# A change to a kernel

A Trainium2 kernel in raw Bass. Each change is traced through the code before it is run; then its result is given, and at the end why.

## The inputs

From the reference program:

~~~python
kernel_name = 'mk_seq_preln_d2_jaxref_r8_1499e8'
~~~

The reference program's inputs, by name, type and shape:

~~~text
L0_attn_hidden_states: float32 [4, 1024, 128]
L0_attn_wq: float32 [128, 128]
L0_attn_bq: float32 [128]
L0_attn_wk: float32 [128, 128]
L0_attn_bk: float32 [128]
L0_attn_wv: float32 [128, 128]
L0_attn_bv: float32 [128]
L0_attn_wo: float32 [128, 128]
L0_attn_bo: float32 [128]
L0_attn_wfq: float32 [128, 128]
L0_attn_bfq: float32 [128]
L0_attn_wfg: float32 [128, 128]
L0_attn_bfg: float32 [128]
L0_attn_up: float32 [16, 1, 8]
L0_attn_uz: float32 [16, 1, 8]
L0_ffn_gate_w: float32 [64, 128]
L0_ffn_gate_b: float32 [64]
L0_ffn_w1: float32 [64, 88, 128]
L0_ffn_w2: float32 [64, 128, 88]
L0_ffn_w3: float32 [64, 88, 128]
L0_ffn_ws1: float32 [176, 128]
L0_ffn_ws2: float32 [128, 176]
L0_ffn_ws3: float32 [176, 128]
L1_attn_ln1_g: float32 [128]
L1_attn_ln1_b: float32 [128]
L1_attn_wq: float32 [128, 128]
L1_attn_wk: float32 [128, 128]
L1_attn_wv: float32 [128, 128]
L1_attn_wo: float32 [128, 128]
L1_attn_bo: float32 [128]
L1_attn_ln2_g: float32 [128]
L1_attn_ln2_b: float32 [128]
L1_attn_w_ff1: float32 [128, 512]
L1_attn_b_ff1: float32 [512]
L1_attn_w_ff2: float32 [512, 128]
L1_attn_b_ff2: float32 [128]
L1_attn_w_d: float32 [128, 128]
L1_attn_b_d: float32 [128]
L1_ffn_router_w: float32 [8, 128]
L1_ffn_gate_w: float32 [8, 128, 256]
L1_ffn_gate_b: float32 [8, 256]
L1_ffn_up_w: float32 [8, 128, 256]
L1_ffn_up_b: float32 [8, 256]
L1_ffn_down_w: float32 [8, 256, 128]
L1_ffn_down_b: float32 [8, 128]
~~~

## The kernel

This version passes the check below. Parts that the changes do not touch are left out, as marked.

~~~python
from contextlib import ExitStack
import concourse.bass as bass
from concourse import mybir
F32 = mybir.dt.float32
F32R = mybir.dt.float32r
BF16 = mybir.dt.bfloat16
I32 = mybir.dt.int32
U32 = mybir.dt.uint32
ALU = mybir.AluOpType
ACT = mybir.ActivationFunctionType
X_AXIS = mybir.AxisListType.X
P = 128
D = 128
B, S = 4, 1024
NT = B * S // P
TB = S // P
H0, DH0 = 16, 8
GH = 4
NG = H0 // GH
R = 32
EPS = 1e-5
START = 1
def stand_alone(eng):
    eng.nop(nofuse=True)
class Steps:
    def __init__(self, eng, sem, base=0, alone=False):
        self.eng, self.sem, self.base, self.alone, self.n = eng, sem, base, alone, 0
    def done(self, ins):
        ins.then_inc(self.sem, 1)
        self.n += 1
    def settle(self):
        self.eng.wait_ge(self.sem, self.base + self.n)
        if self.alone:
            stand_alone(self.eng)
    def do(self, ins):
        self.done(ins)
        self.settle()
def project_batches(nc, t, sem, ps):
    ctx = ExitStack()
    with ctx:
        def sb(name, shape, dt=F32):
            return ctx.enter_context(nc.sbuf_tensor(name, shape, dt))
# ... lines 43 to 49 left out
        mv = sb("mv", [P, TB, 2])
# ... lines 51 to 53 left out
        xT = sb("xT", [P, S])
# ... lines 55 to 62 left out
        X, qkv, gco = t["X"], t["qkv"], t["gco"]
        loaded, own, rst, trd, act, pe = (sem(n) for n in (
# ... lines 65 to 85 left out
        DVE_STEPS = TB + 11
        ACT_STEPS = 2 + 1 + 2 + 1
        PE_STEPS = 5
# ... lines 89 to 136 left out
        def _(a):
            a.wait_ge(loaded, N_LOADED)
            with a.Fori(0, B) as b:
# ... lines 140 to 142 left out
                for c in range(2):
                    a.wait_ge(pe, b * PE_STEPS + 2)
                    s.done(a.activation(qT[:, c * 512:(c + 1) * 512], ps[2 + c][:], ACT.Identity,
                                        bias=cols[:, 0:1]))
                a.wait_ge(pe, b * PE_STEPS + 4)
                a.wait_ge(own, 3 + b * DVE_STEPS + TB + 5)
                for c in range(2):
                    s.done(a.activation(cT[:, c * 512:(c + 1) * 512], ps[2 + c][:], ACT.Tanh,
                                        bias=cbias[:, 1:2]))
# ... lines 152 to 186 left out
def attend(nc, t, sem, ps):
    ctx = ExitStack()
    with ctx:
        def sb(name, shape, dt=F32):
            return ctx.enter_context(nc.sbuf_tensor(name, shape, dt))
# ... lines 192 to 203 left out
        mx, rowmax = sb("mx", [P, TB, GH, 2]), sb("rowmax", [P, TB, GH])
# ... lines 205 to 225 left out
        FIRST = sorted(halves(0, "Q", 0) + halves(0, "K", 0) + maxima(0.1, 0) + halves(5.2, "Q", 1)
# ... lines 227 to 240 left out
        NF, NE = len(FIRST), len(batch_events(False))
        NFD, NED = by_dve(FIRST), by_dve(batch_events(False))
        assert NE % NB == 0
        class Events:
# ... lines 245 to 250 left out
            def bank(self, n):
# ... lines 252 to 255 left out
        def _(sp):
# ... lines 257 to 260 left out
            rows = t["ybuf"].rearrange("(p n) d -> p (n d)", p=P)
# ... lines 262 to 269 left out
        def _(pool):
# ... lines 271 to 286 left out
            def build(b, u):
# ... lines 288 to 291 left out
                part = lambda w: qkv[:, tiles, w * D + g * R:w * D + (g + 1) * R]\
# ... lines 293 to 329 left out
        def _(e):
            def turned(b, kind, u, c):
                return START + (b * NG + u) * 4 + (2 if kind == "K" else 0) + c + 1
            def event(b, ev, n):
                _, kind, u, at = ev.events[n]
                bank = ev.bank(n)
# ... lines 336 to 405 left out
            first = Events(FIRST)
# ... lines 407 to 412 left out
        def _(a):
            def operands(b, ev, n):
                _, kind, u, c = ev.events[n]
                bank, half = ev.bank(n), slice(c * 512, (c + 1) * 512)
# ... lines 417 to 442 left out
            first = Events(FIRST)
# ... lines 444 to 450 left out
        def _(dve):
# ... lines 452 to 454 left out
            def event(b, ev, n):
                _, kind, u, at = ev.events[n]
                bank = ev.bank(n)
# ... lines 458 to 489 left out
            first = Events(FIRST)
# ... lines 491 to 495 left out
CH = 4
NC = NT // CH
E0, K0, CAP, I0 = 64, 6, 64, 88
SI = 2 * I0
ROW = 2 * D
N_TOK = B * S
# ... lines 502 to 507 left out
    s.do(dve.scalar_tensor_tensor(out=tmp[:, 0, :], in0=tmp[:, 0, :], scalar=0.25, in1=tmp[:, 0, :],
                                  op0=ALU.mult, op1=ALU.mult))
    s.do(dve.tensor_tensor(mv[:, 1, :], tmp[:, 0, :], tmp[:, 1, :], ALU.add))
STATS_STEPS = 7
def output_projection(nc, t, sem, ps):
    ctx = ExitStack()
    with ctx:
        def sb(name, shape, dt=F32):
            return ctx.enter_context(nc.sbuf_tensor(name, shape, dt))
# ... lines 517 to 520 left out
        X, att, mv = t["X"], t["att"], t["mv"]
        loaded, biased, taken, turned, turned_sb, proj, added, own, varr = (sem("p3_" + n) for n in (
# ... lines 523 to 557 left out
                        last = e.transpose(ps[i][:, k * P:(k + 1) * P], ctile[:, i, k, :], t["ident"][:])
# ... lines 559 to 580 left out
def gate_and_shared(nc, t, sem, ps):
    ctx = ExitStack()
    with ctx:
        def sb(name, shape, dt=F32):
            return ctx.enter_context(nc.sbuf_tensor(name, shape, dt))
# ... lines 586 to 591 left out
        mx, den = sb("gmx", [P, 2, CH]), sb("gden", [P, 2, CH])
        sc = sb("gsc", [P, CH, E0])
        sel, rep, mask = sb("sel", [P, CH, E0]), sb("rep", [P, CH, E0]), sb("mask", [P, CH, E0])
# ... lines 595 to 598 left out
        hid = sb("hid", [I0, 2, 2 * CH * P])
        X, mv, keys = t["X"], t["mv"], t["keys"]
        (loaded, norm, turned, turned_sb, up, sil, hrd, down, gat, ex, own, kt, stored, ysum) = (
            sem("p4_" + n) for n in ("loaded", "x_normed", "turned", "turned_copied", "up_done", "silu_done",
                                     "hidden_ready", "down_done", "gate_done", "exp_done", "dve_steps",
                                     "keys_turned", "rows_stored", "z_added"))
        block = ctx.enter_context(nc.Block())
        rows = t["rows"].rearrange("(c k p) r -> c p k r", k=CH, p=P)
        DVE_STEPS = 9 + 3 * CH
        FIRST = 2
# ... lines 609 to 623 left out
        def _(a):
            with a.Fori(0, NC // 2) as c2:
                for i in range(2):
# ... lines 627 to 633 left out
                    a.activation(silu[:], t["bank23"][0:I0, :], ACT.Silu).then_inc(sil, 1)
        @block.tensor
        def _(e):
            e.wait_ge(loaded, 16 * 6)
            with e.Fori(0, NC // 2) as c2:
                for i in range(2):
# ... lines 640 to 643 left out
                    last.then_inc(turned, 1)
# ... lines 645 to 662 left out
                    last.then_inc(down, 1)
                    e.wait_ge(own, FIRST + (c + 1) * DVE_STEPS)
# ... lines 665 to 669 left out
        def _(dve):
            dve.wait_ge(loaded, 16 * 6)
# ... lines 672 to 680 left out
            with dve.Fori(0, NC // 2) as c2:
                for i in range(2):
                    c = 2 * c2 + i
                    s = Steps(dve, own, FIRST + c * DVE_STEPS, alone=True)
                    dve.wait_ge(stored, START + 16 * c)
# ... lines 686 to 688 left out
                    bc = lambda ap: ap.unsqueeze(2).broadcast_to([P, CH, E0])
# ... lines 690 to 692 left out
                    dve.wait_ge(sil, c + 1)
                    dve.tensor_tensor(hid[:, i, :], silu[:], t["bank45"][0:I0, :], ALU.mult).then_inc(hrd, 1)
                    dve.wait_ge(ex, c + 1)
# ... lines 696 to 714 left out
                    dve.wait_ge(down, c + 1)
                    xc = X[:, bass.ds(c * CH, CH), :]
                    dve.tensor_tensor(xc, xc, ps[6][:].rearrange("p (k d) -> p k d", k=CH),
                                      ALU.add).then_inc(ysum, 1)
                    dve.wait_ge(kt, START + c + 1)
                    dve.tensor_copy(keys[:, bass.ds(c * CH * P, CH * P)], ps[7][0:E0, :]).then_inc(t["keys_in"], 1)
            dve.wait_ge(t["keys_in"], NC)
def pick_slots(nc, t, sem, ps):
    ctx = ExitStack()
    with ctx:
        def sb(name, shape, dt=F32):
            return ctx.enter_context(nc.sbuf_tensor(name, shape, dt))
# ... lines 727 to 729 left out
        first = sb("firstk", [P, CAP])
# ... lines 731 to 734 left out
        own, turned = sem("p5_dve_steps"), sem("p5_turned")
        block = ctx.enter_context(nc.Block())
        @block.vector
        def _(dve):
# ... lines 739 to 750 left out
            dve.wait_ge(turned, 1)
# ... lines 752 to 759 left out
        def _(e):
            e.wait_ge(own, t["pick_steps"] - 5)
            e.transpose(ps[0][0:CAP, 0:E0], found[:], t["ident"][0:E0, 0:E0]).then_inc(turned, 1)
def routed_experts(nc, t, sem, ps):
    ctx = ExitStack()
    with ctx:
        def sb(name, shape, dt=F32):
            return ctx.enter_context(nc.sbuf_tensor(name, shape, dt))
        GT = 4
        NGR = E0 // 2 // GT
        EG = 2 * GT
# ... lines 771 to 777 left out
        xT = sb("xgT", [P, GT * P])
        silu = sb("silu5", [I0, GT * P])
        hid = sb("hid5", [I0, GT * P])
        sr = sb("scorerank", [P, GT, 2])
        dst = sb("dstf", [P, GT])
        wl, ixr, gth, turned, turned_sb, up, sil, hrd, down, own, sct, yrd = (sem("p6_" + n) for n in (
# ... lines 784 to 786 left out
        DVE_STEPS = EG + 4
        tok, full, gidx = t["tok"], t["full"], t["gidx"]
        @block.sync
        def _(sp):
            for counter in (down, yrd, hrd):
                sp.sem_inc(counter, START)
            with sp.Fori(0, NGR // 2) as g2:
                for i in range(2):
                    g = 2 * g2 + i
                    sp.wait_ge(down, START + g)
                    sp.dma_start(w1[:, i, :], t["w1T"][:, bass.ds(g * EG * I0, EG * I0)]).then_inc(wl, 16)
                    sp.dma_start(w3[:, i, :], t["w3T"][:, bass.ds(g * EG * I0, EG * I0)]).then_inc(wl, 16)
                    sp.dma_start(w2[:, i, :], t["w2T"][:, bass.ds(g * EG * D, EG * D)]).then_inc(wl, 16)
        @block.gpsimd
        def _(pool):
# ... lines 802 to 809 left out
            with pool.Fori(0, NGR // 2) as g2:
                for i in range(2):
# ... lines 812 to 814 left out
                    pool.tensor_copy(sidx[i][:], gidx[:, bass.ds(g * GT, GT)]).then_inc(ixr, 1)
# ... lines 816 to 827 left out
        def _(a):
            with a.Fori(0, NGR // 2) as g2:
                for i in range(2):
                    g = 2 * g2 + i
                    a.wait_ge(turned, g + 1)
                    a.activation(xT[:], ps[0][:], ACT.Copy).then_inc(turned_sb, 1)
                    a.wait_ge(up, g + 1)
                    a.activation(silu[:], ps[1][0:I0, :], ACT.Silu).then_inc(sil, 1)
        @block.tensor
        def _(e):
            with e.Fori(0, NGR // 2) as g2:
                for i in range(2):
# ... lines 840 to 843 left out
                    last.then_inc(turned, 1)
# ... lines 845 to 859 left out
                    last.then_inc(down, 1)
        @block.vector
        def _(dve):
            with dve.Fori(0, NGR // 2) as g2:
                for i in range(2):
# ... lines 865 to 883 left out
                    dve.wait_ge(sil, g + 1)
                    dve.tensor_tensor(hid[:], silu[:], ps[2][0:I0, :], ALU.mult).then_inc(hrd, 1)
                    dve.wait_ge(down, START + g + 1)
                    dve.tensor_tensor(yo[i][:], ps[3][:].rearrange("p (k d) -> p k d", k=GT),
                                      sr[:, :, 0].unsqueeze(2).broadcast_to([P, GT, D]),
                                      ALU.mult).then_inc(yrd, 1)
H1, DH1 = 4, 32
FF = 4 * D
E1, F1 = 8, 256
KSCALE = DH1 ** -0.25
def rstd_of(pool, t, own, steps, ready):
    pool.wait_ge(own, steps)
    pool.tensor_tensor(t["mv"][:, 1, :], t["mv"][:, 1, :], t["neg_half"][:, 0:NT], ALU.pow).then_inc(ready, 1)
def normalise_chunk(dve, out, src, mv, c):
    for k in range(CH):
        tile = c * CH + k
        last = dve.tensor_scalar(out[:, k, :], src[:, tile, :], mv[:, 0, bass.ds(tile, 1)],
                                 mv[:, 1, bass.ds(tile, 1)], ALU.subtract, ALU.mult)
    return last
def combine(nc, t, sem, ps):
    ctx = ExitStack()
    with ctx:
        def sb(name, shape, dt=F32):
            return ctx.enter_context(nc.sbuf_tensor(name, shape, dt))
# ... lines 908 to 910 left out
        X, XO, mv = t["X"], t["XO"], t["mv"]
        ld, summed, added, stat, own, var1, nrm = (sem("p7_" + n) for n in (
# ... lines 913 to 916 left out
        def _(sp):
            for counter in (summed,):
                sp.sem_inc(counter, START)
            with sp.Fori(0, NC // 2) as c2:
                for i in range(2):
                    c = 2 * c2 + i
                    sp.wait_ge(summed, START + c)
                    sp.dma_start(yk[:, i, :, :], y[c]).then_inc(ld, 16)
# ... lines 925 to 930 left out
        def _(dve):
            with dve.Fori(0, NC // 2) as c2:
                for i in range(2):
                    c = 2 * c2 + i
                    dve.wait_ge(ld, (c + 1) * 16)
# ... lines 936 to 941 left out
                    dve.tensor_tensor(xc, xc, ysum[:], ALU.add).then_inc(added, 1)
                    dve.wait_ge(added, c + 1)
                    for k in range(CH):
                        dve.bn_stats(stats[:, c * CH + k, :], X[:, c * CH + k, :]).then_inc(stat, 1)
# ... lines 946 to 948 left out
            with dve.Fori(0, NC) as c:
                normalise_chunk(dve, XO[:, bass.ds(c * CH, CH), :], X, mv, c).then_inc(nrm, 1)
                dve.wait_ge(nrm, c + 1)
# ... lines 952 to 955 left out
def linear_attention(nc, t, sem, ps):
    ctx = ExitStack()
    with ctx:
        def sb(name, shape, dt=F32):
            return ctx.enter_context(nc.sbuf_tensor(name, shape, dt))
        CB = TB // CH
# ... lines 962 to 975 left out
        XO, mv = t["XO"], t["mv"]
        ld, own, nrm, act, pe, biased, stat, rst, own2 = (sem("p8_" + n) for n in (
# ... lines 978 to 980 left out
        DVE_STEPS, ACT_STEPS, PE_STEPS = 6 * CB + 5 + 2, 4 * CB + 1 + 2, 4 * CB + 4
        @block.sync
        def _(sp):
            for dst, n in ((wk[:], "l1_wk"), (wqv[:, 0:D], "l1_wq"), (wqv[:, D:2 * D], "l1_wv"),
                           (wo[:], "l1_wo"), (block32[:], "block32")):
                sp.dma_start(dst, t[n]).then_inc(ld, 16)
            sp.dma_start(bo[:], t["l1_bo"].partition_broadcast(P)).then_inc(ld, 16)
            for i, n in enumerate(("ln1_g", "ln1_b")):
                sp.dma_start(lncol[:, i:i + 1], t[n].rearrange("(p a) -> p a", a=1)).then_inc(ld, 16)
        LOADED = 16 * 8
        @block.gpsimd
        def _(pool):
            pool.wait_ge(ld, LOADED)
            with pool.Fori(0, B) as b:
                pool.wait_ge(nrm, (b + 1) * CB)
# ... lines 996 to 1001 left out
        def _(e):
            e.wait_ge(ld, LOADED)
            with e.Fori(0, B) as b:
                a0, d0 = b * ACT_STEPS, b * DVE_STEPS
                for c in range(CB):
                    e.wait_ge(nrm, b * CB + c + 1)
# ... lines 1008 to 1041 left out
                e.wait_ge(own, d0 + DVE_STEPS)
        @block.scalar
        def _(a):
            a.wait_ge(ld, LOADED)
# ... lines 1046 to 1069 left out
        def _(dve):
            dve.wait_ge(ld, LOADED)
            with dve.Fori(0, B) as b:
                a0, p0 = b * ACT_STEPS, b * PE_STEPS
                s = Steps(dve, own, b * DVE_STEPS)
                for c in range(CB):
                    normalise_chunk(dve, h[:, c, :, :], XO, mv, b * CB + c).then_inc(nrm, 1)
                for c in range(CB):
# ... lines 1078 to 1083 left out
                    for j in range(2):
                        v = ps[2 + j][:].rearrange("p (k w h d) -> p k w h d", k=2, w=2, h=H1)
                        for k in range(2):
                            m = qm[:, (2 * j + k) * H1:(2 * j + k + 1) * H1]
                            last = dve.tensor_tensor(
                                qs[:, 2 * j + k, :].rearrange("p (h d) -> p h d", h=H1), v[:, k, 0, :, :],
                                m.unsqueeze(2).broadcast_to([P, H1, DH1]), ALU.subtract)
# ... lines 1091 to 1095 left out
                    s.done(dve.tensor_tensor(qs[:].rearrange("p k (h d) -> p (k h) d", h=H1), q4,
                                             qd[:].unsqueeze(2).broadcast_to([P, CH * H1, DH1]), ALU.mult))
# ... lines 1098 to 1101 left out
                s.do(dve.tensor_scalar(km[:, 1:2], km[:, 0:1], -KSCALE, None, ALU.mult))
# ... lines 1103 to 1106 left out
                s.do(dve.scalar_tensor_tensor(out=cmat[:], in0=ps[5][:, 0:D], scalar=krec[:],
                                              in1=block32[:], op0=ALU.mult, op1=ALU.mult))
                dve.wait_ge(pe, p0 + 4 * CB + 4)
                dve.wait_ge(biased, b + 1)
                for c in range(CB):
                    xc = XO[:, bass.ds(b * TB + c * CH, CH), :]
                    s.done(dve.tensor_tensor(xc, xc, ps[6 + c][:].rearrange("p (k d) -> p k d", k=CH),
                                             ALU.add))
# ... lines 1115 to 1117 left out
                assert s.n == DVE_STEPS, (s.n, DVE_STEPS)
            dve.wait_ge(stat, NT)
            finish_stats(dve, Steps(dve, own2), stats, mv, tmp, NT)
def feed_forward(nc, t, sem, ps):
    ctx = ExitStack()
    with ctx:
        def sb(name, shape, dt=F32):
            return ctx.enter_context(nc.sbuf_tensor(name, shape, dt))
        NF = FF // P
        wf1, wf2, wd = sb("wf1", [P, FF]), sb("wf2", [P, NF, D]), sb("wd", [P, D])
        lncol, bf1 = sb("ln2col", [P, 2]), sb("bf1", [P, NF])
        bf2, bd = sb("bf2", [P, D]), sb("bd", [P, D])
        h, hT = sb("h2", [P, 2, CH, D]), sb("h2T", [P, CH * P])
        f = sb("f2", [P, NF, CH * P])
        y, yT = sb("y2", [P, CH, D]), sb("y2T", [P, CH * P])
        yb = sb("yb2", [P, 2, CH, D])
        stats, tmp = sb("stats9", [P, NT, 6]), sb("tmp9", [P, 2, NT])
        X, XO, mv = t["X"], t["XO"], t["mv"]
        ld, nrm, turned, hts, f1, gl, f2, ysum, yturned, yts, d1, xs, stat, own, rst, yb_r, xb_r = (
            sem("p9_" + n) for n in (
                "loaded", "normed", "turned", "turned_copied", "ff1_done", "gelu_done", "ff2_done",
                "y_summed", "y_turned", "y_copied", "wd_done", "x_added", "stats", "dve_steps",
                "rstd_ready", "y_biased", "x_biased"))
        block = ctx.enter_context(nc.Block())
        @block.sync
        def _(sp):
            for counter in (ysum, yts, xs, gl, f2, turned, yturned):
                sp.sem_inc(counter, START)
            for dst, n in ((wf1[:], "w_ff1"), (wd[:], "w_d")):
                sp.dma_start(dst, t[n]).then_inc(ld, 16)
            sp.dma_start(wf2[:], t["w_ff2"].rearrange("(f p) d -> p f d", p=P)).then_inc(ld, 16)
            sp.dma_start(bf1[:], t["b_ff1"]).then_inc(ld, 16)
            sp.dma_start(bf2[:], t["b_ff2"].partition_broadcast(P)).then_inc(ld, 16)
# ... lines 1151 to 1156 stand in the diff
            pool.wait_ge(ld, LOADED)
            with pool.Fori(0, NC // 2) as c2:
                for i in range(2):
                    c = 2 * c2 + i
                    cs = bass.ds(c * CH, CH)
                    pool.wait_ge(ysum, START + c)
                    pool.tensor_tensor(yb[:, i, :, :], XO[:, cs, :],
# ... lines 1164 to 1169 stand in the diff
        def _(e):
            e.wait_ge(ld, LOADED)
            def back(c):
                e.wait_ge(gl, START + (c + 1) * NF)
                e.wait_ge(ysum, START + c)
                for k in range(CH):
                    for n in range(NF):
                        last = e.matmul(ps[5][:, k * D:(k + 1) * D], f[:, n, k * P:(k + 1) * P], wf2[:, n, :],
                                        start=(n == 0), stop=(n == NF - 1))
                last.then_inc(f2, 1)
                e.wait_ge(ysum, START + c + 1)
                e.wait_ge(yts, START + c)
                for k in range(CH):
                    last = e.transpose(ps[6][:, k * P:(k + 1) * P], y[:, k, :], t["ident"][:])
                last.then_inc(yturned, 1)
                e.wait_ge(yts, START + c + 1)
# ... lines 1186 to 1190 left out
            with e.Fori(0, NC // 2) as c2:
                for i in range(2):
                    c = 2 * c2 + i
                    e.wait_ge(nrm, c + 1)
                    for k in range(CH):
                        last = e.transpose(ps[0][:, k * P:(k + 1) * P], h[:, i, k, :], t["ident"][:])
                    last.then_inc(turned, 1)
                    e.wait_ge(hts, c + 1)
                    for n in range(NF):
                        e.wait_ge(gl, START + c * NF + n)
# ... lines 1201 to 1204 left out
        def _(a):
            a.wait_ge(ld, LOADED)
            with a.Fori(0, NC) as c:
                a.wait_ge(turned, START + c + 1)
                a.activation(hT[:], ps[0][:], ACT.Identity, bias=lncol[:, 1:2],
                             scale=lncol[:, 0:1]).then_inc(hts, 1)
                a.wait_ge(f2, START + c)
                for n in range(NF):
                    a.wait_ge(f1, c * NF + n + 1)
                    a.activation(f[:, n, :], ps[1 + n][:], ACT.Gelu_apprx_tanh,
                                 bias=bf1[:, n:n + 1]).then_inc(gl, 1)
                a.wait_ge(yturned, START + c + 1)
                a.activation(yT[:], ps[6][:], ACT.Copy).then_inc(yts, 1)
        @block.vector
        def _(dve):
            with dve.Fori(0, NC // 2) as c2:
                for i in range(2):
                    c = 2 * c2 + i
                    dve.wait_ge(turned, START + c)
                    normalise_chunk(dve, h[:, i, :, :], XO, mv, c).then_inc(nrm, 1)
                    dve.wait_ge(f2, START + c + 1)
                    dve.wait_ge(yb_r, c + 1)
                    dve.wait_ge(yturned, START + c)
                    dve.tensor_tensor(y[:], ps[5][:].rearrange("p (k d) -> p k d", k=CH), yb[:, i, :, :],
                                      ALU.add).then_inc(ysum, 1)
                    dve.wait_ge(d1, c + 1)
                    dve.wait_ge(xb_r, c + 1)
                    xc = X[:, bass.ds(c * CH, CH), :]
                    dve.tensor_tensor(xc, xc, ps[7][:].rearrange("p (k d) -> p k d", k=CH),
                                      ALU.add).then_inc(xs, 1)
                    dve.wait_ge(xs, START + c + 1)
                    for k in range(CH):
# ... lines 1237 to 1408 stand in the diff
            return c.enter_context(nc.sbuf_tensor(name, shape, dt))
        def sem(name):
            return ctx.enter_context(nc.semaphore(name))
        psum = ctx.enter_context(nc.psum_tensor("psum", [P, 4096], F32))
        ps = [psum[:, i * 512:(i + 1) * 512] for i in range(8)]
        t["tp"] = t["bank01"] = psum[:, 0:1024]
        t["bank23"], t["bank45"], t["tp2"] = psum[:, 1024:2048], psum[:, 2048:3072], psum[:, 3072:4096]
        t["scores"] = psum[:, 0:2048].rearrange("p (a b c) -> p a b c", a=2, b=2)
        ident = sb("ident", [P, P])
        t["X"] = sb("X", [P, NT, D])
        t["mv"] = sb("mv_all", [P, 2, NT])
        t["neg_half"] = sb("neg_half", [P, NT])
        t["stat_sem"], t["keys_in"] = sem("p3_stats"), sem("p4_keys_in")
        consts = sem("constants")
        with nc.Block() as block:
            @block.sync
            def _(sp):
                sp.dma_start(ident[:], t["ident"]).then_inc(consts, 16)
# ... lines 1427 to 1430 left out
        t["ident"] = ident
        with ExitStack() as c:
            t["qkv"] = sb("qkv", [P, NT, 3 * D], F32, c)
            t["att"] = t["qkv"][:, :, 0:D]
            with ExitStack() as c2:
                t["gco"] = sb("gco", [P, NT, 2, H0], F32, c2)
                project_batches(nc, t, sem, ps)
                attend(nc, t, sem, ps)
            output_projection(nc, t, sem, ps)
        with ExitStack() as c:
            for n, dt in (("slotv", F32), ("tok", F32), ("full", F32), ("gidx", I32)):
                t[n] = sb(n, [P, E0 // 2], dt, c)
            with ExitStack() as c2:
                t["keys"] = sb("keys", [E0, N_TOK], F32, c2)
                gate_and_shared(nc, t, sem, ps)
                pick_slots(nc, t, sem, ps)
            routed_experts(nc, t, sem, ps)
# ... lines 1448 to 1453 stand in the diff
    u = np.arange(S, dtype=np.float64) - S // 2
    u2_low = np.mod(u * u, 128)
    one = np.ones(S)
    krows = np.stack([u * u - u2_low, u2_low, u * u - u2_low, u2_low, u, u, -one, -one], -1)
    part = np.arange(P)
    return {
        "ident": np.eye(P, dtype=np.float32),
        "kconst": np.ascontiguousarray(krows.reshape(TB, P, 8).transpose(1, 0, 2).astype(np.float32)),
        "hmask": (part[:, None] // DH0 == np.arange(H0)[None]).astype(np.float32),
        "block32": (part[:, None] // DH1 == part[None] // DH1).astype(np.float32),
        "tokv": (N_TOK - P * np.arange(NT)[None] - part[:, None]).astype(np.float32),
    }
def kernel(**inputs):
    import numpy as np
    import concourse.bacc as bacc
    from concourse.bass_utils import run_bass_kernel_spmd
# ... lines 1470 to 1490 left out
    for n in ("gate_b", "up_b"):
        arrays[n + "1"] = f1[n].reshape(E1 * F1 // P, P).T
# ... lines 1493 to 1496 left out
    t["rows"] = nc.dram_tensor("token_rows", (N_TOK, ROW), F32, kind="Internal").ap()
    t["ybuf"] = nc.dram_tensor("pick_rows", (N_TOK * K0, D), F32, kind="Internal").ap()
# ... lines 1499 to 1501 left out
~~~

## The check

Each version is built for the chip and then run in the instruction-level simulator with its race detector on. The run must end, and the outputs must be finite and agree with the reference within bounds. A version can fail by a data race, a semaphore race, a deadlock, NaN or inf, wrong values, a read of memory that it has not written, or a refusal by the build. The simulator fills memory that was never written with NaN and refuses most reads of bytes that still belong to an earlier tile.

## Change 1, to the kernel above

~~~diff
--- before.py
+++ after.py
@@ -1151,6 +1151,7 @@
             sp.dma_start(bd[:], t["b_d"].partition_broadcast(P)).then_inc(ld, 16)
             for i, n in enumerate(("ln2_g", "ln2_b")):
                 sp.dma_start(lncol[:, i:i + 1], t[n].rearrange("(p a) -> p a", a=1)).then_inc(ld, 16)
+            t["w7"]["load"](sp)
         LOADED = 16 * 8
         @block.gpsimd
         def _(pool):
@@ -1164,6 +1165,7 @@
                                        bf2[:].unsqueeze(1).broadcast_to([P, CH, D]), ALU.add).then_inc(yb_r, 1)
                     pool.tensor_tensor(X[:, cs, :], X[:, cs, :],
                                        bd[:].unsqueeze(1).broadcast_to([P, CH, D]), ALU.add).then_inc(xb_r, 1)
+            t["w7"]["do_split"](pool)
             rstd_of(pool, t, own, STATS_STEPS, rst)
             pool.wait_ge(rst, 1)
         @block.tensor
@@ -1237,172 +1239,254 @@
                         dve.bn_stats(stats[:, c * CH + k, :], X[:, c * CH + k, :]).then_inc(stat, 1)
             dve.wait_ge(stat, NT)
             finish_stats(dve, Steps(dve, own), stats, mv, tmp, NT)
+def chunks(eng, body):
+    body(0, 0, True, False)
+    with eng.Fori(0, NC // 2 - 1) as c2:
+        for i in range(2):
+            body(2 * c2 + 1 + i, (1 + i) % 2, False, False)
+    body(NC - 1, 1, False, True)
+def expert_weights(nc, t, sb, sem):
+    NF = F1 // P
+    w = {n: sb(n, [P, E1, F1]) for n in ("gate7", "up7")}
+    for n in ("gate7", "up7"):
+        w[n + "_high"], w[n + "_low"] = sb(n + "h", [P, E1, F1], F32R), sb(n + "l", [P, E1, F1], F32R)
+    w["down7"] = sb("down7", [P, E1, NF, D])
+    w["loaded"], w["split_high"], w["split"] = (sem("w7_" + n) for n in ("loaded", "high_parts", "low_parts"))
+    def load(sp):
+        for dst, n in (("gate7", "gate_w1"), ("up7", "up_w1")):
+            sp.dma_start(w[dst][:], t[n].rearrange("e d f -> d e f")).then_inc(w["loaded"], 16)
+        sp.dma_start(w["down7"][:].rearrange("p e n d -> p (e n) d"),
+                     t["down_w1"].rearrange("e (n p) d -> p (e n) d", p=P)).then_inc(w["loaded"], 16)
+    def split(pool):
+        pool.wait_ge(w["loaded"], 48)
+        for n in ("gate7", "up7"):
+            pool.tensor_copy(w[n + "_high"][:], w[n][:]).then_inc(w["split_high"], 1)
+        pool.wait_ge(w["split_high"], 2)
+        for n in ("gate7", "up7"):
+            pool.tensor_tensor(w[n + "_low"][:], w[n][:], w[n + "_high"][:].bitcast(F32), ALU.subtract)\
+                .then_inc(w["split"], 1)
+        pool.wait_ge(w["split"], 2)
+    w["load"], w["do_split"] = load, split
+    return w
 def experts_of_two(nc, t, sem, ps):
     ctx = ExitStack()
     with ctx:
         def sb(name, shape, dt=F32):
             return ctx.enter_context(nc.sbuf_tensor(name, shape, dt))
         NF = F1 // P
+        w = t["w7"]
+        wdn = w["down7"]
+        gate, upw = ([w[n + "_high"], w[n + "_low"]] for n in ("gate7", "up7"))
         rw = sb("rw", [P, E1])
-        wg, wu = sb("wg7", [P, E1, F1]), sb("wu7", [P, E1, F1])
-        wdn = sb("wdn7", [P, E1, NF, D])
         bg, bu = sb("bg7", [P, E1, NF]), sb("bu7", [P, E1, NF])
         bdn = sb("bdn7", [E1, D])
-        xf, xT = sb("xf7", [P, 2, CH, D]), sb("xf7T", [P, 2, CH * P])
+        xf, xT = sb("xf7", [P, CH, D]), sb("xf7T", [P, CH * P])
+        xh, xl = sb("xf7h", [P, 2, CH * P], F32R), sb("xf7l", [P, 2, CH * P], F32R)
         sc, rep, top = sb("sc7", [P, CH, E1]), sb("rep7", [P, CH, E1]), sb("top7", [P, CH, 8])
-        prob, mx, pw = sb("prob7", [P, CH, E1]), sb("mx7", [P, CH]), sb("pw7", [P, CH, E1])
+        prob, mx, pw = sb("prob7", [P, CH, E1]), sb("mx7", [P, CH]), sb("pw7", [P, 2, CH, E1])
         pT = sb("pT7", [E1, CH * P])
         sil = sb("sil7", [P, 2, CH * P])
         hid = sb("hid7", [P, 2, NF, CH * P])
         acc = sb("acc7", [P, 2, CH, D])
         X, mv = t["X"], t["mv"]
-        ld, nrm, turned, xts, own, ex, rt, pt, ptr, db, gu, sl, hd, dn, ac, st = (sem("p10_" + n) for n in (
-            "loaded", "normed", "turned", "turned_copied", "dve_steps", "exp_done", "routed", "p_turned", "p_copied",
-            "bias_done", "gate_up_done", "silu_done", "hidden_ready", "down_done", "accumulated", "stored"))
+        ld, nrm, turned, xts, xls, own, ex, rt, pt, ptr, db, ini, gu, sl, hd, dn, ac, st = (
+            sem("p10_" + n) for n in (
+                "loaded", "normed", "turned", "turned_copied", "low_ready", "dve_steps", "exp_done", "routed",
+                "p_turned", "p_copied", "bias_done", "acc_begun", "gate_up_done", "silu_done",
+                "hidden_ready", "down_done", "accumulated", "stored"))
         block = ctx.enter_context(nc.Block())
         DVE_STEPS = 12 + 2 * CH
         UN = E1 * NF
+        ADDS = E1 * CH
         out = t["out"].rearrange("b (n k p) d -> (b n) p k d", k=CH, p=P)
         @block.sync
         def _(sp):
-            for counter in (hd, turned, st):
+            for counter in (hd, turned, st, ac, ini, rt):
                 sp.sem_inc(counter, START)
             sp.dma_start(rw[:], t["router_wT"]).then_inc(ld, 16)
-            for dst, n in ((wg, "gate_w1"), (wu, "up_w1")):
-                sp.dma_start(dst[:], t[n].rearrange("e d f -> d e f")).then_inc(ld, 16)
-            sp.dma_start(wdn[:].rearrange("p e n d -> p (e n) d"),
-                         t["down_w1"].rearrange("e (n p) d -> p (e n) d", p=P)).then_inc(ld, 16)
             for dst, n in ((bg, "gate_b1"), (bu, "up_b1")):
-                sp.dma_start(dst[:].rearrange("p e n -> p (e n)"),
-                             t[n]).then_inc(ld, 16)
+                sp.dma_start(dst[:].rearrange("p e n -> p (e n)"), t[n]).then_inc(ld, 16)
             sp.dma_start(bdn[:], t["down_b1"]).then_inc(ld, 16)
             with sp.Fori(0, NC // 2) as c2:
                 for i in range(2):
                     c = 2 * c2 + i
-                    sp.wait_ge(ac, (c + 1) * (E1 * CH + 1))
+                    sp.wait_ge(ac, START + (c + 1) * ADDS)
                     sp.dma_start(out[c], acc[:, i, :, :]).then_inc(st, 16)
             sp.wait_ge(st, START + 16 * NC)
-        LOADED = 16 * 7
+        LOADED = 16 * 4
         @block.tensor
         def _(e):
             e.wait_ge(ld, LOADED)
-            with e.Fori(0, NC // 2) as c2:
-                for i in range(2):
-                    c = 2 * c2 + i
-                    e.wait_ge(nrm, c + 1)
-                    for k in range(CH):
-                        last = e.transpose(ps[0][:, k * P:(k + 1) * P], xf[:, i, k, :], t["ident"][:])
-                    last.then_inc(turned, 1)
-                    e.wait_ge(xts, c + 1)
-                    for k in range(CH):
-                        last = e.matmul(ps[1][:, k * E1:(k + 1) * E1], xT[:, i, k * P:(k + 1) * P], rw[:],
-                                        start=True, stop=True)
-                    last.then_inc(rt, 1)
-                    def down(x):
-                        e.wait_ge(hd, START + c * UN + (x + 1) * NF)
-                        e.wait_ge(ac, c * (E1 * CH + 1) + 1 + x * CH)
-                        for k in range(CH):
-                            for n in range(NF):
-                                last = e.matmul(ps[7][:, k * D:(k + 1) * D],
-                                                hid[:, x % 2, n, k * P:(k + 1) * P], wdn[:, x, n, :],
-                                                start=(n == 0), stop=(n == NF - 1))
-                        last.then_inc(dn, 1)
-                    for x in range(E1):
-                        for n in range(NF):
-                            u = x * NF + n
-                            e.wait_ge(hd, START + c * UN + max(u - 1, 0))
-                            e.matmul(ps[2 + 2 * (u % 2)][:], wg[:, x, n * P:(n + 1) * P], xT[:, i, :],
-                                     start=True, stop=True)
-                            e.matmul(ps[3 + 2 * (u % 2)][:], wu[:, x, n * P:(n + 1) * P], xT[:, i, :],
-                                     start=True, stop=True).then_inc(gu, 1)
-                        if x == 0:
-                            e.wait_ge(own, (c + 1) * DVE_STEPS)
-                            stand_alone(e)
-                            for k in range(CH):
-                                last = e.transpose(ps[6][0:E1, k * P:(k + 1) * P], pw[:, k, :], t["ident"][:])
-                            last.then_inc(pt, 1)
-                            e.wait_ge(ptr, c + 1)
-                            for k in range(CH):
-                                last = e.matmul(ps[7][:, k * D:(k + 1) * D], pT[:, k * P:(k + 1) * P], bdn[:],
-                                                start=True, stop=True)
-                            last.then_inc(db, 1)
-                        if x:
-                            down(x - 1)
-                    down(E1 - 1)
-                    e.wait_ge(ac, (c + 1) * (E1 * CH + 1))
+            def turn(c, i):
+                e.wait_ge(nrm, c + 1)
+                e.wait_ge(ini, START + c)
+                for k in range(CH):
+                    last = e.transpose(ps[0][:, k * P:(k + 1) * P], xf[:, k, :], t["ident"][:])
+                last.then_inc(turned, 1)
+            def router(c, i):
+                e.wait_ge(xts, 2 * c + 1)
+                for k in range(CH):
+                    last = e.matmul(ps[1][:, k * E1:(k + 1) * E1], xT[:, k * P:(k + 1) * P], rw[:],
+                                    start=True, stop=True)
+                last.then_inc(rt, 1)
+            def turn_weights(c, i):
+                e.wait_ge(own, (c + 1) * DVE_STEPS)
+                stand_alone(e)
+                for k in range(CH):
+                    last = e.transpose(ps[6][0:E1, k * P:(k + 1) * P], pw[:, i, k, :], t["ident"][:])
+                last.then_inc(pt, 1)
+            def bias(c, i):
+                e.wait_ge(ptr, c + 1)
+                e.wait_ge(xts, 2 * c + 2)
+                for k in range(CH):
+                    last = e.matmul(ps[0][:, k * D:(k + 1) * D], pT[:, k * P:(k + 1) * P], bdn[:],
+                                    start=True, stop=True)
+                last.then_inc(db, 1)
+            def down(c, x):
+                e.wait_ge(hd, START + c * UN + (x + 1) * NF)
+                e.wait_ge(ac, START + c * ADDS + x * CH)
+                for k in range(CH):
+                    for n in range(NF):
+                        last = e.matmul(ps[7][:, k * D:(k + 1) * D], hid[:, x % 2, n, k * P:(k + 1) * P],
+                                        wdn[:, x, n, :], start=(n == 0), stop=(n == NF - 1))
+                last.then_inc(dn, 1)
+            def body(c, i, first, last_chunk):
+                for x in range(E1):
+                    for n in range(NF):
+                        u = x * NF + n
+                        if u == 0:
+                            e.wait_ge(xls, c + 1)
+                        e.wait_ge(hd, START + c * UN + max(u - 1, 0))
+                        for bank, wt in ((2, gate), (3, upw)):
+                            terms = ((0, xh), (0, xl), (1, xh))
+                            for j, (part, rows) in enumerate(terms):
+                                m = e.matmul(ps[bank + 2 * (u % 2)][:], wt[part][:, x, n * P:(n + 1) * P],
+                                             rows[:, i, :], start=(j == 0), stop=(j == len(terms) - 1))
+                        m.then_inc(gu, 1)
+                        if not last_chunk:
+                            if u == 2:
+                                turn(c + 1, 1 - i)
+                            elif u == 4:
+                                router(c + 1, 1 - i)
+                            elif u == 14:
+                                turn_weights(c + 1, 1 - i)
+                            elif u == 15:
+                                bias(c + 1, 1 - i)
+                    if x:
+                        down(c, x - 1)
+                    elif not first:
+                        down(c - 1, E1 - 1)
+                if last_chunk:
+                    down(c, E1 - 1)
+            for step in (turn, router, turn_weights, bias):
+                step(0, 0)
+            chunks(e, body)
         @block.scalar
         def _(a):
             a.wait_ge(ld, LOADED)
-            with a.Fori(0, NC // 2) as c2:
-                for i in range(2):
-                    c = 2 * c2 + i
-                    a.wait_ge(turned, START + c + 1)
-                    a.activation(xT[:, i, :], ps[0][:], ACT.Copy).then_inc(xts, 1)
-                    a.wait_ge(own, c * DVE_STEPS + 2)
-                    a.activation(prob[:], sc[:], ACT.Exp).then_inc(ex, 1)
-                    for u in range(UN):
-                        a.wait_ge(gu, c * UN + u + 1)
-                        a.wait_ge(hd, START + c * UN + max(u - 1, 0))
-                        a.activation(sil[:, u % 2, :], ps[2 + 2 * (u % 2)][:], ACT.Silu,
-                                     bias=bg[:, u // NF, u % NF:u % NF + 1]).then_inc(sl, 1)
+            def turned_rows(c, i):
+                a.wait_ge(turned, START + c + 1)
+                a.wait_ge(rt, START + c)
+                a.activation(xT[:], ps[0][:], ACT.Copy).then_inc(xts, 1)
+                a.activation(xh[:, i, :], ps[0][:], ACT.Copy).then_inc(xts, 1)
+            def exponentials(c):
+                a.wait_ge(own, c * DVE_STEPS + 2)
+                a.activation(prob[:], sc[:], ACT.Exp).then_inc(ex, 1)
+            def body(c, i, first, last_chunk):
+                for u in range(UN):
+                    a.wait_ge(gu, c * UN + u + 1)
+                    a.wait_ge(hd, START + c * UN + max(u - 1, 0))
+                    a.activation(sil[:, u % 2, :], ps[2 + 2 * (u % 2)][:], ACT.Silu,
+                                 bias=bg[:, u // NF, u % NF:u % NF + 1]).then_inc(sl, 1)
+                    if not last_chunk:
+                        if u == 2:
+                            turned_rows(c + 1, 1 - i)
+                        elif u == 7:
+                            exponentials(c + 1)
+            turned_rows(0, 0)
+            exponentials(0)
+            chunks(a, body)
         @block.vector
         def _(dve):
             dve.wait_ge(ld, LOADED)
-            with dve.Fori(0, NC // 2) as c2:
-                for i in range(2):
-                    c = 2 * c2 + i
-                    s = Steps(dve, own, c * DVE_STEPS, alone=True)
+            def bc(ap):
+                return ap.unsqueeze(2).broadcast_to([P, CH, E1])
+            def route(c, i, u, first=False):
+                at = {1: 0, 4: 0, 6: 0, 9: 2, 10: 5, 11: 5 + CH, 12: 7 + CH, 13: 8 + 2 * CH}
+                s = Steps(dve, own, c * DVE_STEPS + at.get(u, 0), alone=True)
+                if u == 1:
                     dve.wait_ge(turned, START + c)
-                    normalise_chunk(dve, xf[:, i, :, :], X, mv, c).then_inc(nrm, 1)
-                    dve.wait_ge(rt, c + 1)
+                    normalise_chunk(dve, xf, X, mv, c).then_inc(nrm, 1)
+                elif u == 4:
+                    dve.wait_ge(xts, 2 * c + 2)
+                    dve.tensor_tensor(xl[:, i, :], xT[:], xh[:, i, :].bitcast(F32), ALU.subtract)\
+                        .then_inc(xls, 1)
+                elif u == 6:
+                    dve.wait_ge(rt, START + c + 1)
                     lg = ps[1][:, 0:CH * E1].rearrange("p (k e) -> p k e", k=CH)
-                    bc = lambda ap: ap.unsqueeze(2).broadcast_to([P, CH, E1])
                     s.do(dve.reduce_max(mx[:], lg, X_AXIS))
                     s.do(dve.tensor_tensor(sc[:], lg, bc(mx[:]), ALU.subtract))
+                elif u == 9:
                     dve.wait_ge(ex, c + 1)
                     s.do(dve.reduce_sum(mx[:], prob[:], X_AXIS))
                     s.do(dve.reciprocal(mx[:], mx[:]))
                     s.do(dve.tensor_tensor(prob[:], prob[:], bc(mx[:]), ALU.mult))
+                elif u == 10:
                     for k in range(CH):
                         s.done(dve.max(top[:, k, :], prob[:, k, :]))
                     s.settle()
+                elif u == 11:
                     s.do(dve.tensor_tensor(mx[:], top[:, :, 0], top[:, :, 1], ALU.add))
                     s.done(dve.tensor_scalar(mx[:], mx[:], 1e-9, None, ALU.add))
+                elif u == 12:
                     s.do(dve.memset(top[:, :, 2:8], 3.0e38))
                     for k in range(CH):
                         s.done(dve.match_replace(rep[:, k, :], top[:, k, :], prob[:, k, :], -3.0e38))
                     s.settle()
+                elif u == 13:
                     s.done(dve.tensor_tensor(rep[:], rep[:], prob[:], ALU.not_equal))
                     s.do(dve.reciprocal(mx[:], mx[:]))
-                    s.do(dve.tensor_tensor(pw[:], prob[:], rep[:], ALU.mult))
-                    s.do(dve.tensor_tensor(pw[:], pw[:], bc(mx[:]), ALU.mult))
-                    assert s.n == DVE_STEPS, s.n
-                    n_acc = c * (E1 * CH + 1)
-                    def add_expert(x):
-                        dve.wait_ge(dn, c * E1 + x + 1)
-                        for k in range(CH):
-                            dve.wait_ge(ac, n_acc + 1 + x * CH)
-                            dve.scalar_tensor_tensor(out=acc[:, i, k, :], in0=ps[7][:, k * D:(k + 1) * D],
-                                                     scalar=pw[:, k, x:x + 1], in1=acc[:, i, k, :],
-                                                     op0=ALU.mult, op1=ALU.add).then_inc(ac, 1)
-                    for x in range(E1):
-                        for n in range(NF):
-                            u = x * NF + n
-                            dve.wait_ge(sl, c * UN + u + 1)
-                            dve.scalar_tensor_tensor(out=hid[:, x % 2, n, :], in0=ps[3 + 2 * (u % 2)][:],
-                                                     scalar=bu[:, x, n:n + 1], in1=sil[:, u % 2, :],
-                                                     op0=ALU.add, op1=ALU.mult).then_inc(hd, 1)
-                        if x == 0:
-                            dve.wait_ge(pt, c + 1)
-                            dve.tensor_copy(pT[:], ps[6][0:E1, :]).then_inc(ptr, 1)
-                            dve.wait_ge(db, c + 1)
-                            dve.wait_ge(st, START + 16 * c)
-                            dve.tensor_tensor(acc[:, i, :, :], X[:, bass.ds(c * CH, CH), :],
-                                              ps[7][:].rearrange("p (k d) -> p k d", k=CH),
-                                              ALU.add).then_inc(ac, 1)
-                        if x:
-                            add_expert(x - 1)
-                    add_expert(E1 - 1)
+                    s.do(dve.tensor_tensor(pw[:, i, :, :], prob[:], rep[:], ALU.mult))
+                    s.do(dve.tensor_tensor(pw[:, i, :, :], pw[:, i, :, :], bc(mx[:]), ALU.mult))
+                elif u == 14:
+                    dve.wait_ge(pt, c + 1)
+                    dve.tensor_copy(pT[:], ps[6][0:E1, :]).then_inc(ptr, 1)
+                elif u == 15:
+                    dve.wait_ge(db, c + 1)
+                    if not first:
+                        dve.wait_ge(st, START + 16 * (c - 1))
+                    dve.tensor_tensor(acc[:, i, :, :], X[:, bass.ds(c * CH, CH), :],
+                                      ps[0][:].rearrange("p (k d) -> p k d", k=CH),
+                                      ALU.add).then_inc(ini, 1)
+            def add_expert(c, i, x):
+                dve.wait_ge(dn, c * E1 + x + 1)
+                for k in range(CH):
+                    if x:
+                        dve.wait_ge(ac, START + c * ADDS + (x - 1) * CH + k + 1)
+                    else:
+                        dve.wait_ge(ini, START + c + 1)
+                    dve.scalar_tensor_tensor(out=acc[:, i, k, :], in0=ps[7][:, k * D:(k + 1) * D],
+                                             scalar=pw[:, i, k, x:x + 1], in1=acc[:, i, k, :],
+                                             op0=ALU.mult, op1=ALU.add).then_inc(ac, 1)
+            def body(c, i, first, last_chunk):
+                for x in range(E1):
+                    for n in range(NF):
+                        u = x * NF + n
+                        dve.wait_ge(sl, c * UN + u + 1)
+                        dve.scalar_tensor_tensor(out=hid[:, x % 2, n, :], in0=ps[3 + 2 * (u % 2)][:],
+                                                 scalar=bu[:, x, n:n + 1], in1=sil[:, u % 2, :],
+                                                 op0=ALU.add, op1=ALU.mult).then_inc(hd, 1)
+                        if not last_chunk:
+                            route(c + 1, 1 - i, u)
+                    if x:
+                        add_expert(c, i, x - 1)
+                    elif not first:
+                        add_expert(c - 1, 1 - i, E1 - 1)
+                if last_chunk:
+                    add_expert(c, i, E1 - 1)
+            for u in range(UN):
+                route(0, 0, u, first=True)
+            chunks(dve, body)
 def network(nc, t):
     with ExitStack() as ctx:
         def sb(name, shape, dt=F32, c=ctx):
@@ -1448,6 +1532,7 @@
         t["XO"] = sb("XO", [P, NT, D])
         combine(nc, t, sem, ps)
         linear_attention(nc, t, sem, ps)
+        t["w7"] = expert_weights(nc, t, sb, sem)
         feed_forward(nc, t, sem, ps)
         experts_of_two(nc, t, sem, ps)
 def constants(np):
~~~

### Trace

1. The hunks in order.
- Feed-forward `sync`: adds `t["w7"]["load"](sp)`, three DMAs on semaphore `w7_loaded`.
- Feed-forward `gpsimd`: adds `t["w7"]["do_split"](pool)` before `rstd_of`, on `split_high` and `split`.
- New `chunks`: chunk 0, a loop of three trips with two chunks each, then chunk 7.
- New `expert_weights`: `gate7`, `up7`, their F32R high and low parts, `down7`.
- `experts_of_two` buffers: weights from `w7`; single `xf`, `xT`; double `xh`, `xl`, `pw`; semaphores `xls`, `ini`; START on `ac`, `ini`, `rt`; LOADED drops to 64.
- Its PE, ACT and DVE programs: chunk c+1's routing (ps[0], ps[1], ps[6]) runs inside chunk c's expert units (ps[2..5], ps[7]).
- `network`: allocates `w7` before `feed_forward`.

2. Space. One `[P, 8, 256]` fp32 tensor is 8 KiB per partition. Six of them plus `down7` (8 KiB) make 56 KiB. X and XO add 32 KiB, and either phase needs about 30 KiB more. That is near 120 KiB of the roughly 208 KiB usable, far from the limit.

3. Weights: who writes them before the first read? Three DMAs increment `loaded` by 16 each, and `pool.wait_ge(w["loaded"], 48)` takes the full total, so no partial count is used. The copies write the high parts; `pool.wait_ge(w["split_high"], 2)` precedes the subtraction. `pool.wait_ge(w["split"], 2)` finishes the low parts inside the feed-forward block. PE reads them, and `down7`, in the next block. The operands are SBUF only, legal for Pool. The names `gate7h`, `gate7l`, `up7h` and `up7l` are each written in full.

4. LOADED. `rw`, `bg`, `bu`, `bdn` are four DMAs, 64 in all, which matches `16 * 4`.

5. Matmul operands. Stationary `wt[part]` and moving `xh`/`xl` are all F32R, written through F32R outputs by Pool, ACT and DVE. The terms high·xh, high·xl, low·xh have start at j=0 and stop at j=2. Each group finishes in its own bank before the next opens, so no `first_mm` clears a live sum. Only low·low is lost. The router still uses the fp32 `xT`, so expert selection does not see rounding.

6. `chunks` indices. Trips c2=0,1,2 give c=1..6 with i = 1,0,1,0,1,0; the ends are (0,0) and (7,1). So i = c mod 2, and c+1 uses 1−i. Every chunk occurs once.

7. `own` offsets with CH=4. u=6: two steps (0→2). u=9: three (2→5). u=10: four (5→9). u=11: two (9→11). u=12: 1+4 (11→16). u=13: four (16→20). The bases 2, 5, 9, 11, 16 match `at`, and DVE_STEPS is 20. Is the unsettled `tensor_scalar` on `mx` at u=11 read too early? The memset's `s.do` at u=12 waits for 12, covering step 11, before the reciprocal at u=13.

8. Prologue, chunk 0. PE `turn` needs nrm 1 and ini 1. ACT needs turned 2, rt 1, then gives xts 1 and 2. PE `router` needs xts 1; rt becomes 2. DVE u=4 needs xts 2, u=6 needs rt 2, then ACT Exp needs own 2, and u=9 needs ex 1. PE `turn_weights` needs own 20, DVE u=14 needs pt 1, `bias` needs ptr 1, u=15 needs db 1. Could a START wait be met by the wrong increment? ini, rt and ac real increments each depend on PE work that already passed its START wait, so only SP's increment can meet them. No cycle here.

9. A middle body, c=3: do the crossed waits form a cycle? DVE after hid(1) normalises chunk 4 into `xf`, gated by `turned` ≥ 1+4; then PE turns it after unit 2. ACT after silu(2) copies it, and PE routes after unit 4. DVE u=4 makes `xl`, u=6 needs the router, ACT does Exp after silu(7), u=9 takes it. DVE u=13 completes own 100, needing only gu 13, already issued before PE's wait at unit 14. DVE u=14 needs pt, issued after unit 14; PE unit 15 needs only hd through unit 13, then `bias` needs ptr from DVE u=14. u=15 needs db. Each wait points to an earlier position, so the pattern moves.

10. The carried expert. In body 3, after unit 1, PE runs `down(2, 7)`: hd ≥ 1+48 and ac ≥ 1+64+28. DVE `add_expert(2, 0, 7)` follows hid(1) and route u=1, waiting dn ≥ 24. Then `down(3, 0)` needs ac ≥ 1+96, met by those four adds. dn is incremented in the same order as it is awaited. In body 7 both the carried expert and `down(7, 7)` run; ac ends at 257, which SP's last store needs.

11. Single buffers, overwritten early? `xT`: ACT's write for chunk 4 waits rt ≥ 1+4 (router 3 done). DVE's read for xl(3) is ordered because PE waited `xls` ≥ 4 before unit 0 of body 3 and only then raises `turned`. `xf`: covered by the `turned` wait. `sc`/`prob`: ex and own gate both directions. `pT`: DVE waited db for the previous chunk before rewriting.

12. ps[0] has several users. `turn(4)` waits ini ≥ 1+4, which follows DVE's acc read for chunk 3. Both ACT copies finish before `bias` by `e.wait_ge(xts, 2 * c + 2)`. DVE's read follows db. ps[1]: router(4) comes after PE waited own 80, past the read of logits 3. ps[6]: ptr of the previous chunk. ps[7] now holds only down results, gated by ac. No two engines share a bank unordered.

13. Double buffers. `xh[1-i]` for c+1 replaces chunk c−1's; ACT has seen `turned` from a PE point after all those matmuls, and DVE's `xl` write follows through xts. `pw[1-i]` is written at u=13; its last reader, `add_expert(c-1, 7)`, finished before `down(c, 0)` by the ac wait, and DVE took dn for that at u=3. `hid` slot 1 is rewritten at unit 2 of body c, after `add_expert(c-1, 7)` took dn; slot 0 at unit 0, after `add_expert(c-1, 6)`.

14. `acc` and stores. For c=2, route u=15 waits st ≥ 1+16, store 0. Store c is issued only after body c+1's first adds, by which time DVE has waited for store c−1; so while DVE waits on st only one store is in flight. Stores 6 and 7 may overlap, but only the total 129 is awaited. Chained adds wait ac up to the k-th add of the previous expert; for x=0 the ini wait covers the acc write.

15. Forecast. No fault survives. The riskiest new access is ps[0], shared by the transposes, two ACT copies, the bias matmul and DVE; `e.wait_ge(ini, START + c)` and `e.wait_ge(xts, 2 * c + 2)` close it. What remains is builder treatment of F32R outputs from Pool, on which the Trainium skill is silent. A pass is expected.

Verdict before the run: it passes the check (chance of passing: 85 in 100).

### Result

The version passed the check.

## Why change 1 passed

A near version failed with a data race:

~~~text
RaceCondition: Single-core race (core 0)
READ(pw7) without proper synchronization with prior op WRITE(pw7) which is DVE instruction #2209, but this READ is only synchronized with DVE instructions through #2208.
Prior Instruction I-12162 : DVE TensorTensor out=[dt.float32@pw7_set:[[64, 128], [1, 32]]] in=[dt.float32@prob7_set:[[32, 128], [1, 32]], dt.float32@rep7_set:[[32, 128], [1, 32]]] op=AluOpType.mult  update:S[p10_dve_steps]++1
Current Instruction I-12165 : DVE TensorTensor out=[dt.float32@pw7_set:[[64, 128], [1, 32]]] in=[dt.float32@pw7_set:[[64, 128], [1, 32]], dt.float32@mx7_set:[[4, 128], [1, 4], [0, 8]]] op=AluOpType.mult  update:S[p10_dve_steps]++1
~~~

From that version to this one:

~~~diff
--- before.py
+++ after.py
@@ -1369,7 +1369,7 @@
                             elif u == 4:
                                 router(c + 1, 1 - i)
-                            elif u == 12:
+                            elif u == 14:
                                 turn_weights(c + 1, 1 - i)
-                            elif u == 14:
+                            elif u == 15:
                                 bias(c + 1, 1 - i)
                     if x:
@@ -1413,5 +1413,5 @@
                 return ap.unsqueeze(2).broadcast_to([P, CH, E1])
             def route(c, i, u, first=False):
-                at = {1: 0, 4: 0, 6: 0, 9: 2, 10: 5, 11: 5 + CH, 12: 7 + CH, 13: 7 + 2 * CH}
+                at = {1: 0, 4: 0, 6: 0, 9: 2, 10: 5, 11: 5 + CH, 12: 7 + CH, 13: 8 + 2 * CH}
                 s = Steps(dve, own, c * DVE_STEPS + at.get(u, 0), alone=True)
                 if u == 1:
~~~

The easiest place to break is the hand-written base for each routing piece in `at`. `Steps.settle` waits for `base + n`, so a base below the true count lets the wait pass early. With `CH = 4`, unit 12 issues one memset and four `match_replace`, taking `own` from 11 to 16. The passing entry, `13: 8 + 2 * CH`, is 16. The waits after the reciprocal and the two multiplies into `pw` are then 18, 19 and 20 in chunk 0, their true counts.

The near version had `13: 7 + 2 * CH`, 15. Its wait after the first multiply was 18, already met by the reciprocal, while that multiply is the 19th increment. The second multiply therefore read `pw7` synchronized only through #2208 and not with #2209, as the message says. The rule is in the code and the message; the Trainium skill's VectorE page also says that the DRAIN does not make a same-engine read-after-write safe.

The other changed lines bear on a separate hazard, which the message does not report: `turn_weights` after unit 12 waits for a full `own`, which DVE reaches only after hidden unit 13, whose matmuls PE has not issued. `elif u == 14` puts the wait after unit 13, and `bias` follows unit 15, past the pT copy's unit 14.

On a chip. No chip run of this version is shown, and a pass in the simulator leaves that open.

The trace in hindsight. Step 7 decided it: its recount "1+4 (11→16)" is exactly the entry the near version had wrong. Step 9 closes the other edited lines: "needing only gu 13, already issued before PE's wait at unit 14". One slip, in step 8: "each depend on PE work that already passed its START wait". For `rt` the START wait is ACT's, `a.wait_ge(rt, START + c)`, and the router's increment follows it through `xts`; the order claimed still holds. Steps 10 and 14 recount correctly: 49, 93, 24, 97, 257 and 129. Step 15's doubt over F32R outputs from Pool was a guess about the builder; the pass settles it for this check only.

To carry over. When a same-engine sequence is cut into pieces with hand-written semaphore bases, recount each piece's increments against the next base; one too low lets a settle pass before the producer it guards.
